# A change to a kernel

A Trainium2 kernel in raw Bass. Each change is traced through the code before it is run; then its result is given, and at the end why.

## The inputs

From the reference program:

~~~python
kernel_name = 'mk_seq_postln_d1_jaxref_r4_9dc92a'
_drawn_inputs = setup_inputs
def setup_inputs(seed: int=0):
    np.random.seed(seed)
    _w = jnp.asarray
    def _L0_attn_setup():
        import jax, jax.numpy as jnp
        import numpy as np
        D_MODEL = 256
        D_STATE = 64
        EXPAND = 2
        D_INNER = D_MODEL * EXPAND
        DT_RANK = 32
        B, L = (4, 1024)
        key = jax.random.key(seed)
        ks = jax.random.split(key, 8)
        s = lambda fan_in: 1.0 / np.sqrt(fan_in)
        return {'x': jax.random.normal(ks[0], (B, L, D_MODEL), dtype=jnp.float32), 'W_in': jax.random.uniform(ks[1], (2 * D_INNER, D_MODEL), minval=-s(D_MODEL), maxval=s(D_MODEL)), 'conv_w': jax.random.uniform(ks[2], (D_INNER, 1, 4), minval=-s(4), maxval=s(4)), 'conv_b': jax.random.uniform(ks[3], (D_INNER,), minval=-s(4), maxval=s(4)), 'W_x': jax.random.uniform(ks[4], (DT_RANK + 2 * D_STATE, D_INNER), minval=-s(D_INNER), maxval=s(D_INNER)), 'W_dt': jax.random.uniform(ks[5], (D_INNER, DT_RANK), minval=-s(DT_RANK), maxval=s(DT_RANK)), 'b_dt': jax.random.uniform(ks[6], (D_INNER,), minval=-s(DT_RANK), maxval=s(DT_RANK)), 'W_out': jax.random.uniform(ks[7], (D_MODEL, D_INNER), minval=-s(D_INNER), maxval=s(D_INNER))}
    _L0_attn_in = _L0_attn_setup()
    def _L0_ffn_setup():
        import jax, jax.numpy as jnp
        import numpy as np
        E = 16
        K = 4
        NG = 4
        TG = 2
        SCALE = 2.5
        NORM_TOPK = True
        H = 256
        I = 128
        SH_I = I * 2
        B, S = (2, 512)
        key = jax.random.key(seed)
        ks = jax.random.split(key, 9)
        def w(k, shape, fan_in):
            return jax.random.normal(k, shape, jnp.float32) * (1.0 / np.sqrt(fan_in))
        return {'hidden_states': jax.random.normal(ks[0], (B, S, H), jnp.float32), 'gate_w': w(ks[1], (E, H), H), 'gate_bias': jnp.zeros((E,), jnp.float32), 'Wg': w(ks[2], (E, I, H), H), 'Wu': w(ks[3], (E, I, H), H), 'Wd': w(ks[4], (E, H, I), I), 'Ws_g': w(ks[5], (SH_I, H), H), 'Ws_u': w(ks[6], (SH_I, H), H), 'Ws_d': w(ks[7], (H, SH_I), SH_I)}
    _L0_ffn_in = _L0_ffn_setup()
    _d = {'L0_attn_x': _L0_attn_in['x'], 'L0_attn_W_in': _L0_attn_in['W_in'], 'L0_attn_conv_w': _L0_attn_in['conv_w'], 'L0_attn_conv_b': _L0_attn_in['conv_b'], 'L0_attn_W_x': _L0_attn_in['W_x'], 'L0_attn_W_dt': _L0_attn_in['W_dt'], 'L0_attn_b_dt': _L0_attn_in['b_dt'], 'L0_attn_W_out': _L0_attn_in['W_out'], 'L0_ffn_gate_w': _L0_ffn_in['gate_w'], 'L0_ffn_gate_bias': _L0_ffn_in['gate_bias'], 'L0_ffn_Wg': _L0_ffn_in['Wg'], 'L0_ffn_Wu': _L0_ffn_in['Wu'], 'L0_ffn_Wd': _L0_ffn_in['Wd'], 'L0_ffn_Ws_g': _L0_ffn_in['Ws_g'], 'L0_ffn_Ws_u': _L0_ffn_in['Ws_u'], 'L0_ffn_Ws_d': _L0_ffn_in['Ws_d']}
    _x0 = _d['L0_attn_x']
    _d['L0_attn_x'] = jax.random.normal(jax.random.fold_in(jax.random.key(seed), 1), (2, 2048, 256), dtype=_x0.dtype)
    del _x0
    return _d
def setup_inputs(seed=0):
    import zlib
    import numpy as np
    out = dict(_drawn_inputs(seed))
    spreads = {'L0_ffn_gate_bias': (0.0, 0.1)}
    factors = {'L0_attn_W_x': 6.592, 'L0_attn_W_dt': 6.322, 'L0_attn_b_dt': 5.03}
    for name, (base, spread) in spreads.items():
        noise = np.random.default_rng([zlib.crc32(name.encode()), seed]).standard_normal(out[name].shape)
        drawn = base * np.exp(spread * noise) if base else spread * noise
        out[name] = jnp.asarray(drawn.astype(out[name].dtype))
    for name, factor in factors.items():
        out[name] = (out[name] * factor).astype(out[name].dtype)
    return out
~~~

## The kernel

This version passes the check below. Parts that the changes do not touch are left out, as marked.

~~~python
import concourse.bass as bass
from concourse import mybir
from contextlib import ExitStack
P = 128
F32 = mybir.dt.float32
F32R = mybir.dt.float32r
BF16 = mybir.dt.bfloat16
I32 = mybir.dt.int32
ALU = mybir.AluOpType
ACT = mybir.ActivationFunctionType
AX_X = mybir.AxisListType.X
EPS = 1e-5
SCALE = 2.5
TOP = 4
# ... lines 15 to 19 left out
def mamba_moe(nc, x_tok, x_T, w_in_T, conv_w, conv_b, w_x_T, w_dt_T, b_dt, w_out_T,
              gate_w_T, gate_bias, wg_T, wu_T, wd_T, ws_g_T, ws_u_T, ws_d_T, out, seq_len):
    N, D = x_tok.shape
    DI = w_in_T.shape[1] // 2
    R = w_dt_T.shape[0]
    TAPS = conv_w.shape[2]
    E, _, I = wg_T.shape
    SH = ws_d_T.shape[0]
    T = 512
    NT = N // T
    SUB = T // P
    KD, KI, KS = D // P, DI // P, SH // P
    NG = 4
    EG = E // NG
    ROW = D + 2 * E
    CAP = N + P
    IDLE = E * CAP
    NTILES = -(-(N * TOP // P + E) // SUB) * SUB
    HALO = TAPS - 1
    x_buf = nc.dram_tensor("x_buf", (IDLE + P, ROW), F32).ap()
    y_buf = nc.dram_tensor("y_buf", (TOP * N, D), F32).ap()
    with ExitStack() as ctx:
# ... lines 42 to 48 left out
        counts = sb("counts", [P, E])
        pad_row = sb("pad_row", [P, ROW])
# ... lines 51 to 60 left out
        pad_at = sb("pad_at", [1, E], I32)
        p0 = ExitStack()
        raw_gu = sb("raw_gu", [P, E, KD, 2 * I], F32, p0)
# ... lines 64 to 69 stand in the diff
        wout = p1sb("wout", [P, KI, D])
        gw = p1sb("gw", [P, KD, E])
        gw_hi, gw_lo = (p1sb(n, [P, KD, E], F32R) for n in ("gw_hi", "gw_lo"))
# ... lines 73 to 78 left out
        keep = p1sb("keep", [P, NT])
        tri = p1sb("tri", [P, P], BF16)
# ... lines 81 to 94 stand in the diff
        sg = p1sb("sg", [P, KS, T])
        sh = p1sb("sh", [P, KS, T])
# ... lines 97 to 106 left out
        cmp_a, cmp_b = p1sb("cmp_a", [P, SUB, NG, NG]), p1sb("cmp_b", [P, SUB, NG, NG])
        gkeep, gpen = p1sb("gkeep", [P, SUB * NG]), p1sb("gpen", [P, SUB * NG])
        top8, pos8 = p1sb("top8", [P, SUB, 8]), p1sb("pos8", [P, SUB, 8])
# ... lines 110 to 117 stand in the diff
        RING = 4
        t_hi, t_lo = ([p2sb(f"{n}{i}", [P, KD, T], F32R) for i in range(2)] for n in ("t_hi", "t_lo"))
# ... lines 120 to 124 left out
        ew_gu_hi, ew_gu_lo = (p2sb(n, [P, E, KD, 2 * I], F32R) for n in ("ew_gu_hi", "ew_gu_lo"))
        ew_d_hi, ew_d_lo = (p2sb(n, [P, E, D], F32R) for n in ("ew_d_hi", "ew_d_lo"))
# ... lines 127 to 139 left out
        win_f = sp[:, :, :].rearrange("p a b -> p (a b)").rearrange("p (k n) -> p k n", k=KD)
        wsgu_f = sh[:, :, :]
        wdt_f = sg[0:2 * R, 0, :]
# ... lines 143 to 154 stand in the diff
            y_used0 y_used1 y_used2 y_used3 y_used4 y_used5 y_used6 y_used7 y_summed
            o_bn o_agg o_norm o_ready o_done stored""".split()
        s = {n: sem(n) for n in names}
        def at_least_alone(eng, name, n):
# ... lines 159 to 161 left out
            eng.wait_ge(s["ones_ready"], 1)
            eng.wait_ge(s[name], n)
        def at_least(eng, name, n):
            if isinstance(n, int) and n <= 0:
                return
            eng.wait_ge(s[name], n)
# ... lines 168 to 172 left out
        def table_values(eng, table, q, most):
            return nc.values_load_multi_w_load_instructions(
                table[0:1, bass.ds(SUB * q, SUB)], engines=(eng.engine,), min_val=0, max_val=most,
                skip_runtime_bounds_check_because="the table is clamped to these bounds")[1]
# ... lines 177 to 180 left out
        def each_quad(eng, iteration):
            def body(j):
                for u in range(RING):
                    iteration(j, u)
            body(0)
# ... lines 186 to 191 stand in the diff
        def _(sp_):
            sp_.dma_start(win_f, w_in_T.rearrange("(k p) n -> p k n", p=P)).then_inc(s["w_in_in"], 16)
            def load_x(t):
                at_least(sp_, "x_hi_done", t)
                at_least(sp_, "x_lo_done", t)
                sp_.dma_start(xT[:, :, :], x_T.rearrange("(k p) n -> p k n", p=P)[:, :, bass.ds(t * T, T)]) \
# ... lines 198 to 204 stand in the diff
            sp_.dma_start(cbias[:, :], conv_b).then_inc(s["consts_in"], 16)
            sp_.dma_start(dtbias[:, :], b_dt).then_inc(s["consts_in"], 16)
            sp_.dma_start(gbias[:, :], gate_bias.to_broadcast([P, E])).then_inc(s["consts_in"], 16)
            for i in range(2):
                sp_.dma_start(wx[:, :, i * R:(i + 1) * R],
                              w_x_T.rearrange("(k p) n -> p k n", p=P)[:, :, 0:R]).then_inc(s["w_x_in"], 16)
                sp_.dma_start(wdt_f[i * R:(i + 1) * R, :], w_dt_T).then_inc(s["w_dt_in"], 16)
            sp_.dma_start(wout[:, :, :], w_out_T.rearrange("(k p) n -> p k n", p=P)).then_inc(s["w_out_in"], 16)
            load_tok(0)
            sp_.dma_start(gw[:, :, :], gate_w_T.rearrange("(k p) n -> p k n", p=P)).then_inc(s["gate_in"], 16)
# ... lines 215 to 217 left out
            sp_.dma_start(wsd[:, :, :], ws_d_T.rearrange("(k p) n -> p k n", p=P)).then_inc(s["w_sd_in"], 16)
            load_x(1)
            for e in range(E):
                for i, w in enumerate((wg_T, wu_T)):
                    sp_.dma_start(raw_gu[:, e, :, i * I:(i + 1) * I],
                                  w[e, :, :].rearrange("(k p) i -> p k i", p=P)).then_inc(s["raw_in"], 16)
                sp_.dma_start(raw_d[:, e, :], wd_T[e, :, :]).then_inc(s["raw_in"], 16)
            with sp_.Fori(1, NT - 1) as t:
                load_x(t + 1)
                load_tok(t)
# ... lines 228 to 239 stand in the diff
                for i, first in enumerate(table_values(sp_, tile_at, q, IDLE)):
                    sp_.dma_start(tiles_in[:, slot, i, :], x_buf[bass.ds(first, P), :]) \
# ... lines 242 to 245 left out
            def load_results(j):
                for u in range(YR):
                    at_least(sp_, f"y_used{u}", j)
                    sp_.dma_start(y_in[u][:, :, :], y_buf.rearrange("(k n p) d -> p n k d", k=TOP, p=P)
                                  [:, bass.ds(YR * j + u, 1), :, :].squeeze(1)).then_inc(s[f"y_in{u}"], 16)
# ... lines 251 to 255 left out
        def _(pool):
# ... lines 257 to 274 left out
                               allow_small_or_imprecise_dtypes=True).then_inc(s["const_ready"], 1)
            nc.gpsimd.iota(tile_no[:, :], pattern=[[P, TC]], base=0, channel_multiplier=1,
# ... lines 277 to 282 stand in the diff
                    at_least(pool, "s1_evac", 2 * KI * t + KI + c + 1)
                    if c == 0:
                        at_least(pool, "wout_mm", 2 * t)
                    nc.gpsimd.tensor_tensor(m[:, c, :], xc[:, c, :], zs[:, c, :], ALU.mult).then_inc(s["m_done"], 1)
            def x_low(t):
                at_least(pool, "x_hi_done", t + 1)
# ... lines 289 to 295 stand in the diff
                    for k in range(TOP):
                        nc.gpsimd.indirect_dma_start(
                            out=x_buf, out_offset=bass.IndirectOffsetOnAxis(ap=row_id[:, b, k:k + 1], axis=0),
                            in_=row[:, b, :], in_offset=None).then_inc(s["sent"], 16)
            x_low(0)
# ... lines 301 to 306 stand in the diff
                if not first:
                    send(t - 1)
            tile(0, first=True)
# ... lines 310 to 317 stand in the diff
                at_least_alone(pool, "y_half1", q + 1)
                at_least_alone(pool, "y_id_done", SUB * (q + 1))
# ... lines 320 to 335 left out
        def _(pe):
            def in_proj(t, chunks):
                for j in chunks:
# ... lines 339 to 346 left out
                    mm.then_inc(s["s1_mm"], 1)
            def dt_in(t):
# ... lines 349 to 352 left out
                mm.then_inc(s["wx_mm"], 1)
# ... lines 354 to 363 left out
            def out_proj(t):
                at_least(pe, "y_done", KI * (t + 1))
                for b in range(SUB):
# ... lines 367 to 369 left out
                    if b % 2:
                        mm.then_inc(s["wout_mm"], 1)
            def transposes(t):
                for b in range(SUB):
                    at_least(pe, "x1_done", SUB * t + b + 1)
                    for k in range(KD):
                        mm = pe.transpose(psum[:, 4 + k, b * P:(b + 1) * P], x1[:, b, k * P:(k + 1) * P], ident[:, :])
                mm.then_inc(s["xt_mm"], 1)
# ... lines 378 to 398 left out
            def ranks(t):
                at_least(pe, "sel_done", t + 1)
                at_least(pe, "routed", t)
                for b in range(SUB):
                    o = psum[:, 3, (SUB + b) * E:(SUB + b + 1) * E]
                    pe.matmul(o, tri[:, :], sel16[:, b, :], start=True, stop=b == 0)
                    for q in range(b):
                        pe.matmul(o, ones[:, :], sel16[:, q, :], start=False, stop=q == b - 1)
                for b in range(SUB):
                    mm = pe.matmul(psum[:, 3, 2 * SUB * E:(2 * SUB + 1) * E], ones[:, :], sel16[:, b, :],
                                   start=b == 0, stop=b == SUB - 1)
                mm.then_inc(s["rank_mm"], 1)
            def shared_down(t):
                at_least(pe, "h_done", KS * (t + 1))
                for b in range(SUB):
# ... lines 414 to 416 left out
                    if b % 2:
                        mm.then_inc(s["sd_mm"], 1)
            def tile(t, first=False, last=False):
# ... lines 420 to 427 left out
                out_proj(t)
                if not last:
# ... lines 430 to 440 stand in the diff
            pe.wait_ge(s["win_h"], 1)
            pe.wait_ge(s["win_l"], 1)
# ... lines 443 to 455 left out
            pe.wait_ge(s["wsgu_l"], 1)
# ... lines 457 to 470 left out
            mm.then_inc(s["table_mm"], 1)
# ... lines 472 to 496 left out
            def turn_act(j, u):
# ... lines 498 to 501 left out
                    mm = pe.transpose(psum[:, 4, i * P:(i + 1) * P], e_act[:, i, :], ident[:, :])
# ... lines 503 to 508 stand in the diff
                for i, e in enumerate(experts):
                    o = psum[:, 6 + i // 2, (i % 2) * D:(i % 2 + 1) * D]
                    r = slice(i * P, (i + 1) * P)
# ... lines 512 to 517 left out
            def iteration(j, u):
# ... lines 519 to 524 left out
                    experts = tile_experts(q + 1)
# ... lines 526 to 536 stand in the diff
        @block.scalar
        def _(act):
            A = nc.scalar.activation
            def split_x(t):
                at_least(act, "xT_in", 16 * (t + 1))
                at_least(act, "s1_mm", 2 * KI * t)
                A(x_hi[:, :, :], xT[:, :, :], ACT.Copy).then_inc(s["x_hi_done"], 1)
            def conv_in(t, chunks):
                for c in chunks:
                    at_least(act, "s1_mm", 2 * KI * t + c + 1)
                    at_least(act, "halo_done", t + 1)
                    at_least(act, "m_done", KI * t)
                    at_least(act, "wx_mm", t)
# ... lines 550 to 563 stand in the diff
                at_least(act, "wdt_mm", KI * t)
                A(dt[:, :], psum[0:2 * R, 2, :], ACT.Copy).then_inc(s["dt_hi"], 1)
            def exps(t, chunks):
                for c in chunks:
                    at_least(act, "wdt_mm", KI * t + c + 1)
                    at_least(act, "y_done", KI * t)
                    A(sp[:, c, :], psum[:, 4 + c % 2, :], ACT.Exp, bias=dtbias[:, c:c + 1]).then_inc(s["exp_done"], 1)
            def logs(t, chunks):
                for c in chunks:
                    at_least(act, "exp_clamped", KI * t + c + 1)
                    A(sp[:, c, :], sp[:, c, :], ACT.Ln, bias=1.0).then_inc(s["ln_done"], 1)
            def x1T_high(t):
                at_least(act, "xt_mm", t + 1)
                at_least(act, "sgu_mm", KS * t)
                A(x1T_hi[:, :, :], psum[:, 4:4 + KD, :], ACT.Copy).then_inc(s["x1T_h"], 1)
            def gate_exp(t):
                at_least(act, "gate_mm", t + 1)
                A(score[:, :, :], psum[:, 3, 0:SUB * E].rearrange("p (b e) -> p b e", e=E), ACT.Exp,
# ... lines 582 to 593 stand in the diff
                    conv_in(t + 1, range(0, 2))
                logs(t, range(0, 2))
# ... lines 596 to 613 stand in the diff
                    dt_high(t + 1)
# ... lines 615 to 618 left out
            A(win_hi[:, :, :], win_f, ACT.Copy).then_inc(s["win_h"], 1)
# ... lines 620 to 625 left out
            A(wdt_hi[:, :], wdt_f, ACT.Copy).then_inc(s["wdt_h"], 1)
            dt_high(0)
            act.wait_ge(s["gate_in"], 16)
            A(gw_hi[:, :, :], gw[:, :, :], ACT.Copy).then_inc(s["gw_h"], 1)
            act.wait_ge(s["w_sgu_in"], 32)
# ... lines 631 to 636 stand in the diff
            tile(1)
            with act.Fori(2, NT - 2) as t:
# ... lines 639 to 654 stand in the diff
                at_least(act, "gu_mm", q - 1)
                A(t_hi[par][:, k, :], psum[:, 2 + k, :], ACT.Copy).then_inc(s["t_h"], 1)
# ... lines 657 to 662 left out
            def act_high(j, u):
# ... lines 664 to 666 left out
                A(a_hi[:, :], psum[:, 4, :], ACT.Copy).then_inc(s["a_h"], 1)
# ... lines 668 to 673 left out
            def iteration(j, u):
                gate_silu(j, u)
                if u + 2 < quads_left(j):
                    for k in range(KD):
                        x_high(j, u + 2, k)
# ... lines 679 to 685 stand in the diff
            each_quad(act, iteration)
# ... lines 687 to 700 left out
        def _(dve):
            V = nc.vector
            def f32(ap):
                return ap.bitcast(F32)
            def inverse_root(v, neg_half, half_bits, y, h, name, n):
# ... lines 706 to 710 left out
                V.tensor_scalar(neg_half, v, -0.5, None, ALU.mult).then_inc(s[name], 1)
# ... lines 712 to 714 left out
                for i in range(NEWTON):
                    then(V.tensor_tensor(h, y, y, ALU.mult))
                    then(V.tensor_tensor(h, h, neg_half, ALU.mult))
# ... lines 718 to 738 stand in the diff
                 .then_inc(s["dt_lo"], 1)
            def clamp(t, chunks):
                for c in chunks:
                    at_least(dve, "exp_done", KI * t + c + 1)
                    V.tensor_scalar(sp[:, c, :], sp[:, c, :], EXP_MAX, None, ALU.min).then_inc(s["exp_clamped"], 1)
            def softplus(t, chunks):
                for c in chunks:
                    at_least(dve, "ln_done", KI * t + c + 1)
                    V.scalar_tensor_tensor(sp[:, c, :], psum[:, 4 + c % 2, :], dtbias[:, c:c + 1], sp[:, c, :],
                                           ALU.add, ALU.max).then_inc(s["sp_done"], 1)
                for c in chunks:
                    at_least(dve, "sp_done", KI * t + c + 1)
                    at_least(dve, "m_done", KI * t + c + 1)
                    V.tensor_tensor(m[:, c, :], m[:, c, :], sp[:, c, :], ALU.mult).then_inc(s["y_done"], 1)
            def layer_norm(t):
# ... lines 754 to 756 left out
                for h in range(2):
                    at_least(dve, "wout_mm", 2 * t + h + 1)
                    V.scalar_tensor_tensor(x1[:, 2 * h:2 * h + 2, :], xtok[:, 2 * h:2 * h + 2, :], 2.0,
                                           psum[:, 4 + h, :].rearrange("p (b d) -> p b d", d=D),
                                           ALU.mult, ALU.add).then_inc(s["ln_in"], 1)
# ... lines 762 to 769 left out
                V.tensor_scalar(var[:, :], mv[:, :, 1], EPS, None, ALU.add).then_inc(s["norm_step"], 1)
                dve.wait_ge(s["norm_step"], n + 1)
                inverse_root(var[:, :], neg_half[:, :], half_bits[:, :], rstd[:, :], newton[:, :], "norm_step", n + 1)
                for b in range(SUB):
                    V.tensor_scalar(x1[:, b, :], x1[:, b, :], mv[:, b, 0:1], rstd[:, b:b + 1],
                                    ALU.subtract, ALU.mult).then_inc(s["x1_done"], 1)
            def x1T_low(t):
                at_least(dve, "x1T_h", t + 1)
                V.tensor_tensor(x1T_lo[:, :, :], psum[:, 4:4 + KD, :], f32(x1T_hi[:, :, :]), ALU.subtract) \
# ... lines 779 to 784 stand in the diff
                for h in range(2):
                    at_least(dve, "sd_mm", 2 * t + h + 1)
# ... lines 787 to 799 left out
            def route(t):
                done[0] = 0
                dve.wait_ge(s["gate_exp"], t + 1)
                step(V.tensor_scalar(flat(sfc[:, :, :]), flat(score[:, :, :]), 1.0, None, ALU.add), t)
                step(V.reciprocal(flat(score[:, :, :]), flat(sfc[:, :, :])), t)
                step(V.tensor_tensor(sfc[:, :, :], score[:, :, :],
                                     gbias[:, :].unsqueeze(1).to_broadcast([P, SUB, E]), ALU.add), t)
                grp = flat(sfc[:, :, :]).rearrange("p (g j k) -> p g j k", j=2, k=2)
                mx, mn = (v[:, :, :, :].rearrange("p b g k -> p (b g) k") for v in (pmx, pmn))
                step(V.tensor_tensor(mx, grp[:, :, 0, :], grp[:, :, 1, :], ALU.max), t, False)
                step(V.tensor_tensor(mn, grp[:, :, 0, :], grp[:, :, 1, :], ALU.min), t)
                step(V.tensor_tensor(g1[:, :], mx[:, :, 0], mx[:, :, 1], ALU.max), t, False)
                step(V.tensor_tensor(g2[:, :], mx[:, :, 0], mx[:, :, 1], ALU.min), t, False)
                step(V.tensor_tensor(g3[:, :], mn[:, :, 0], mn[:, :, 1], ALU.max), t)
                step(V.tensor_tensor(g2[:, :], g2[:, :], g3[:, :], ALU.max), t)
                step(V.tensor_tensor(gsc[:, :], g1[:, :], g2[:, :], ALU.add), t)
                gs = gsc[:, :].rearrange("p (b g) -> p b g", g=NG)
                one, other = (gs.unsqueeze(a).to_broadcast([P, SUB, NG, NG]) for a in (3, 2))
                ca, cb = (v[:, :, :, :] for v in (cmp_a, cmp_b))
                step(V.tensor_tensor(ca, other, one, ALU.is_gt), t, False)
                step(V.tensor_tensor(cb, other, one, ALU.is_equal), t)
                step(V.tensor_tensor(cb, cb, before[:, :, :].unsqueeze(1).to_broadcast([P, SUB, NG, NG]), ALU.mult), t)
                step(V.tensor_tensor(ca, ca, cb, ALU.add), t)
                step(V.tensor_reduce(g1[:, :], ca.rearrange("p b g k -> p (b g) k"), axis=AX_X, op=ALU.add), t)
                step(V.tensor_scalar(gkeep[:, :], g1[:, :], float(GROUPS_KEPT), None, ALU.is_lt), t)
                step(V.tensor_scalar(gpen[:, :], gkeep[:, :], 1.0, LOWEST, ALU.subtract, ALU.mult), t, False)
                pk = picked[:, :, :].rearrange("p b (g j) -> p (b g) j", j=EG)
                sf = sfc[:, :, :].rearrange("p b (g j) -> p (b g) j", j=EG)
                step(V.tensor_tensor(pk, sf, gkeep[:, :].unsqueeze(2).to_broadcast([P, SUB * NG, EG]), ALU.mult), t)
                step(V.tensor_tensor(pk, pk, gpen[:, :].unsqueeze(2).to_broadcast([P, SUB * NG, EG]), ALU.add),
# ... lines 830 to 836 stand in the diff
                step(V.tensor_reduce(nabove[:, :], above[:, :, :], axis=AX_X, op=ALU.add), t, False)
                step(V.tensor_tensor_scan(flat(posn[:, :, :]), flat(block_start[:, :, :]), flat(equal[:, :, :]), 0.0,
                                          ALU.mult, ALU.add), t)
                step(V.tensor_tensor(posn[:, :, :], posn[:, :, :],
                                     nabove[:, :].unsqueeze(2).to_broadcast([P, SUB, E]), ALU.add), t)
                step(V.scalar_tensor_tensor(posn[:, :, :], posn[:, :, :], float(TOP), equal[:, :, :],
                                            ALU.is_le, ALU.mult), t)
                step(V.tensor_tensor(sel[:, :, :], posn[:, :, :], above[:, :, :], ALU.add), t)
                V.tensor_copy(sel16[:, :, :], sel[:, :, :]).then_inc(s["sel_done"], 1)
                step(V.tensor_tensor(wsel[:, :, :], score[:, :, :], sel[:, :, :], ALU.mult), t, False)
                step(V.tensor_tensor_scan(flat(slots[:, :, :]), flat(ones_f[:, :, :]), flat(sel[:, :, :]), 0.0,
                                          ALU.mult, ALU.add), t)
# ... lines 849 to 855 stand in the diff
                step(V.scalar_tensor_tensor(row[:, :, D + E:ROW], slots[:, :, :], float(N),
# ... lines 857 to 863 stand in the diff
                                     ALU.add), t)
                step(V.tensor_tensor(counts[:, :], counts[:, :], psum[:, 3, 2 * SUB * E:(2 * SUB + 1) * E],
                                     ALU.add), t)
                step(V.scalar_tensor_tensor(posn[:, :, :], posn[:, :, :], 1.0, sel[:, :, :],
                                            ALU.add, ALU.mult), t, alone=True)
                for b in range(SUB):
                    step(V.max(pos8[:, b, :], posn[:, b, :]), t, b == SUB - 1)
                V.tensor_scalar(row_id[:, :, :], pos8[:, :, 0:TOP], 1.0, None, ALU.subtract).then_inc(s["routed"], 1)
                assert done[0] == STEPS, done[0]
            def table():
                n = [0]
                def then(ins):
# ... lines 876 to 882 stand in the diff
                then(V.tensor_copy(ends[0][:, 8:8 + E], ntile_i[:, :]))
                then(V.tensor_scalar(row_step[:, :], ends[0][:, 8:8 + E], -float(P), float(CAP), ALU.mult, ALU.add))
                for i, d in enumerate((1, 2, 4, 8)):
                    a, b = ends[(0, 1, 2, 1)[i]], ends[(1, 2, 1, 2)[i]]
                    then(V.tensor_tensor(b[:, 8:8 + E], a[:, 8:8 + E], a[:, 8 - d:8 - d + E], ALU.add))
                S2 = [P, TC, E]
                then(V.tensor_tensor(is_past[:, :, :], tile_no[:, :].unsqueeze(2).to_broadcast(S2),
                                     ends[2][:, 8:8 + E].unsqueeze(1).to_broadcast(S2), ALU.is_ge))
                then(V.tensor_tensor(past_step[:, :, :], is_past[:, :, :],
                                     row_step[:, :].unsqueeze(1).to_broadcast(S2), ALU.mult))
                then(V.tensor_reduce(tile_ef[:, :], is_past[:, :, :], axis=AX_X, op=ALU.add))
                then(V.tensor_scalar(tile_ef[:, :], tile_ef[:, :], float(E - 1), None, ALU.min))
                then(V.tensor_reduce(tile_row[:, :], past_step[:, :, :], axis=AX_X, op=ALU.add))
# ... lines 896 to 906 stand in the diff
                softplus(t, range(0, 2))
# ... lines 908 to 925 stand in the diff
                x1T_low(t)
                if not first:
                    residual(t - 1)
            dve.wait_ge(s["win_h"], 1)
            V.tensor_tensor(win_lo[:, :, :], win_f, f32(win_hi[:, :, :]), ALU.subtract).then_inc(s["win_l"], 1)
            V.memset(keep[:, :], 1.0).then_inc(s["keep_one"], 1)
            V.memset(xs[:, :, T:T + HALO], 0.0).then_inc(s["keep_one"], 1)
# ... lines 933 to 945 left out
            V.tensor_tensor(wdt_lo[:, :], wdt_f[0:R, :], f32(wdt_hi[0:R, :]), ALU.subtract).then_inc(s["wdt_l"], 1)
            dt_low(0)
            dve.wait_ge(s["gw_h"], 1)
            V.tensor_tensor(gw_lo[:, :, :], gw[:, :, :], f32(gw_hi[:, :, :]), ALU.subtract).then_inc(s["gw_l"], 1)
            dve.wait_ge(s["wsgu_h"], 1)
            V.tensor_tensor(wsgu_lo[:, :, :], wsgu_f, f32(wsgu_hi[:, :, :]), ALU.subtract).then_inc(s["wsgu_l"], 1)
# ... lines 952 to 956 left out
            with dve.Fori(2, NT - 2) as t:
                tile(t)
# ... lines 959 to 981 stand in the diff
                q, slot, turn, par = quad(j, u)
                at_least(dve, "t_h", KD * q + k + 1)
                V.tensor_tensor(t_lo[par][:, k, :], psum[:, 2 + k, :], f32(t_hi[par][:, k, :]), ALU.subtract) \
                 .then_inc(s["t_l"], 1)
            def weigh(j, u):
# ... lines 987 to 991 left out
                for i, e in enumerate(experts):
                    V.scalar_tensor_tensor(e_act[:, i, :], g_act[:, i, :], tiles_in[:, slot, i, bass.ds(D + e, 1)],
                                           up[:, i, I:2 * I], ALU.mult, ALU.mult).then_inc(s["e_mul"], 1)
# ... lines 995 to 1001 left out
            def act_low(j, u):
                q, slot, turn, par = quad(j, u)
                at_least(dve, "a_h", q + 1)
                V.tensor_tensor(a_lo[:, :], psum[:, 4, :], f32(a_hi[:, :]), ALU.subtract).then_inc(s["a_l"], 1)
# ... lines 1006 to 1025 left out
            def sums(j, h):
                g = 2 * j + h
                x2 = [res[:, bass.ds(SUB * g + i, 1), :].squeeze(1) for i in range(SUB)]
                for i in range(SUB):
                    y = y_in[h * SUB + i]
                    at_least(dve, "y_paired", SUB * g + i + 1)
                    V.tensor_tensor(y[:, 0, :], y[:, 0, :], y[:, 1, :], ALU.add).then_inc(s["y_summed"], 1)
# ... lines 1033 to 1042 left out
            def norm(j, h):
# ... lines 1044 to 1046 left out
                V.tensor_scalar(o_var[:, :], o_mv[:, :, 1], EPS, None, ALU.add).then_inc(s["o_norm"], 1)
# ... lines 1048 to 1101 left out
~~~

## The check

Each version is built for the chip and then run in the instruction-level simulator with its race detector on. The run must end, and the outputs must be finite and agree with the reference within bounds. A version can fail by a data race, a semaphore race, a deadlock, NaN or inf, wrong values, a read of memory that it has not written, or a refusal by the build. The simulator fills memory that was never written with NaN and refuses most reads of bytes that still belong to an earlier tile.

## Change 1, to the kernel above

~~~diff
--- before.py
+++ after.py
@@ -64,6 +64,13 @@
         raw_d = sb("raw_d", [P, E, D], F32, p0)
         p1sb = lambda name, shape, dt=F32: sb(name, shape, dt, p0)
         win_hi, win_lo = (p1sb(n, [P, KD, 2 * DI], F32R) for n in ("win_hi", "win_lo"))
+        xT = p1sb("xT", [P, KD, T])
+        x_hi, x_lo = (p1sb(n, [P, KD, T], F32R) for n in ("x_hi", "x_lo"))
+        xs = p1sb("xs", [P, KI, HALO + T])
+        xc = p1sb("xc", [P, KI, T])
+        zs = p1sb("zs", [P, KI, T])
+        m = p1sb("m", [P, KI, T])
+        sp = p1sb("sp", [P, KI, T])
         wx = p1sb("wx", [P, KI, 2 * R])
         wdt_hi = p1sb("wdt_hi", [2 * R, DI], F32R)
         wdt_lo = p1sb("wdt_lo", [R, DI], F32R)
@@ -81,14 +88,6 @@
         ones = p1sb("ones", [P, P], BF16)
         before = p1sb("before", [P, NG, NG])
         tok_row = p1sb("tok_row", [P, SUB])
-        xT = p1sb("xT", [P, KD, T])
-        x_hi, x_lo = (p1sb(n, [P, KD, T], F32R) for n in ("x_hi", "x_lo"))
-        xtok = p1sb("xtok", [P, SUB, D])
-        xs = p1sb("xs", [P, KI, HALO + T])
-        xc = p1sb("xc", [P, KI, T])
-        zs = p1sb("zs", [P, KI, T])
-        m = p1sb("m", [P, KI, T])
-        sp = p1sb("sp", [P, KI, T])
         dt = p1sb("dt", [2 * R, T], F32R)
         x1 = p1sb("x1", [P, SUB, D])
         x1T_hi, x1T_lo = (p1sb(n, [P, KD, T], F32R) for n in ("x1T_hi", "x1T_lo"))
@@ -110,8 +109,9 @@
         nabove, wsum = p1sb("nabove", [P, SUB]), p1sb("wsum", [P, SUB])
         slots, ones_f = p1sb("slots", S3), p1sb("ones_f", S3)
         block_start = p1sb("block_start", S3)
-        row = p1sb("row", [P, SUB, ROW])
-        row_id = p1sb("row_id", [P, SUB, TOP], I32)
+        row, row_end = p1sb("row", [P, SUB, ROW]), p1sb("row_end", [P, SUB, ROW])
+        xtok = row_end[:, :, 0:D]
+        row_id, row_id_end = (p1sb(n, [P, SUB, TOP], I32) for n in ("row_id", "row_id_end"))
         p0.close()
         p2 = ctx.enter_context(ExitStack())
         p2sb = lambda name, shape, dt=F32: sb(name, shape, dt, p2)
@@ -143,12 +143,12 @@
         names = """w_in_in w_x_in w_dt_in w_out_in gate_in w_sgu_in w_sd_in consts_in
             win_h win_l wdt_h wdt_l gw_h gw_l wsgu_h wsgu_l
             ones_ready keep_one keep_ready pre_zero id_zero id_ready tri_one tri_ready before_one before_ready const_ready
-            xT_in xtok_in x_hi_done x_lo_done s1_mm s1_evac halo_done conv_step xc_done m_done
+            xT_in xtok_in x_hi_done x_lo_done s1_mm s1_evac halo_done conv_step tap_done conv_step_pool xc_done m_done
             wx_mm dt_hi dt_lo wdt_mm exp_done exp_clamped ln_done sp_done y_done
             wout_mm ln_in bn bn_mv norm_step x1_done x1_twice xt_mm x1T_h x1T_l
             gate_mm gate_exp route_step sel_done rank_mm routed row_x sent
             sgu_mm ssilu h_done sd_mm res_done
-            raw_in table_step table_mm table_done pad_ready pads_out ew_hi ew_lo
+            raw_in table_step table_mm table_done pad_at_done pad_ready pads_out ew_hi ew_lo ew_lo_pool
             tile_in0 tile_in1 tile_in2 tile_in3 t_mm t_h t_l gu_mm g_silu e_mul at_mm a_h a_l y_mm
             y_half0 y_half1 y_id_done y_sent0 y_sent1
             y_in0 y_in1 y_in2 y_in3 y_in4 y_in5 y_in6 y_in7 y_paired
@@ -186,6 +186,18 @@
             with eng.Fori(1, NQ // RING - 1) as j:
                 body(j)
             body(NQ // RING - 1)
+        PART = E // 4
+        gu_parts = [slice(i * PART, (i + 1) * PART) for i in range(4)]
+        d_parts = [slice(0, E // 2), slice(E // 2, E)]
+        GU_POOL = 2
+        CONV_DVE = KI // 2
+        STEPS_DVE, STEPS_POOL = HALO * CONV_DVE, HALO * (KI - CONV_DVE)
+        tap_out = [sg[:, 0, :], sg[:, 1, :], sh[:, 0, :], sh[:, 1, :], zs[:, 2, :], zs[:, 3, :]]
+        assert len(tap_out) == STEPS_POOL
+        def tap_added(eng, t, n):
+            if isinstance(t, int) and not 0 < t < NT:
+                return
+            at_least(eng, "conv_step_pool", STEPS_POOL * t + n)
         block = ctx.enter_context(nc.Block())
         taps = cw_taps
         @block.sync
@@ -198,7 +210,7 @@
                    .then_inc(s["xT_in"], 16)
             def load_tok(t):
                 at_least(sp_, "ln_in", 2 * t)
-                sp_.dma_start(xtok[:, :, :], x_tok.rearrange("(n p) d -> p n d", p=P)[:, bass.ds(t * SUB, SUB), :]) \
+                sp_.dma_start(xtok, x_tok.rearrange("(n p) d -> p n d", p=P)[:, bass.ds(t * SUB, SUB), :]) \
                    .then_inc(s["xtok_in"], 16)
             load_x(0)
             sp_.dma_start(cw_taps[:, :, :], conv_w).then_inc(s["consts_in"], 16)
@@ -228,12 +240,14 @@
             load_tok(NT - 1)
             at_least(sp_, "pad_ready", 1)
             sp_.dma_start(x_buf[IDLE:IDLE + P, :], pad_row[:, :]).then_inc(s["pads_out"], 16)
-            at_least(sp_, "table_done", 3)
-            for e in range(E):
-                first = sp_.value_load(pad_at[0:1, e:e + 1], min_val=0, max_val=IDLE)
-                sp_.dma_start(x_buf[bass.ds(first, P), :], pad_row[:, :]).then_inc(s["pads_out"], 16)
+            at_least(sp_, "pad_at_done", 1)
+            for g in range(NG):
+                firsts = table_values(sp_, pad_at, g, IDLE)
+                for first in firsts:
+                    sp_.dma_start(x_buf[bass.ds(first, P), :], pad_row[:, :]).then_inc(s["pads_out"], 16)
             at_least(sp_, "pads_out", 16 * (E + 1))
             at_least(sp_, "sent", 16 * SUB * TOP * NT)
+            at_least(sp_, "table_done", 2)
             def load_tiles(j, u):
                 q, slot, turn, _ = quad(j, u)
                 at_least(sp_, "y_id_done", SUB * (q - RING + 1))
@@ -277,6 +291,14 @@
                            allow_small_or_imprecise_dtypes=True).then_inc(s["const_ready"], 1)
             nc.gpsimd.memset(pad_row[:, 0:D + E], 0.0)
             nc.gpsimd.memset(pad_row[:, D + E:ROW], float(TOP * N)).then_inc(s["pad_ready"], 1)
+            def conv(t):
+                for n in range(STEPS_POOL):
+                    c = CONV_DVE + n // HALO
+                    at_least(pool, "tap_done", STEPS_POOL * (t - 1) + n + 1)
+                    if n % HALO:
+                        tap_added(pool, t, n)
+                    nc.gpsimd.tensor_tensor(xc[:, c, :], xc[:, c, :], tap_out[n], ALU.add) \
+                             .then_inc(s["conv_step_pool"], 1)
             def gate_product(t):
                 for c in range(KI):
                     at_least(pool, "xc_done", KI * t + c + 1)
@@ -289,7 +311,7 @@
                 at_least(pool, "s1_mm", 2 * KI * t)
                 nc.gpsimd.tensor_tensor(x_lo[:, :, :], xT[:, :, :], x_hi[:, :, :].bitcast(F32), ALU.subtract) \
                          .then_inc(s["x_lo_done"], 1)
-            def send(t):
+            def send(t, row=row, row_id=row_id):
                 at_least_alone(pool, "routed", t + 1)
                 at_least_alone(pool, "row_x", t + 1)
                 for b in range(SUB):
@@ -301,6 +323,7 @@
             gate_product(0)
             x_low(1)
             def tile(t, first=False, more=True):
+                conv(t + 1)
                 gate_product(t + 1)
                 if more:
                     x_low(t + 2)
@@ -310,8 +333,13 @@
             with pool.Fori(1, NT - 2) as t:
                 tile(t)
             tile(NT - 2, more=False)
+            for i in range(GU_POOL):
+                r = gu_parts[i]
+                at_least(pool, "ew_hi", i + 1)
+                nc.gpsimd.tensor_tensor(ew_gu_lo[:, r, :, :], raw_gu[:, r, :, :], ew_gu_hi[:, r, :, :].bitcast(F32),
+                                        ALU.subtract).then_inc(s["ew_lo_pool"], 1)
             send(NT - 2)
-            send(NT - 1)
+            send(NT - 1, row_end, row_id_end)
             def send_results(j, u):
                 q, slot, turn, par = quad(j, u)
                 at_least_alone(pool, "y_half0", q + 1)
@@ -430,11 +458,13 @@
                     in_proj(t + 1, range(KI + 2, 2 * KI))
                 if not first:
                     shared_up(t - 1, 1)
+                if not first and not last:
+                    ranks(t - 1)
                 if not last:
                     dt_in(t + 1)
-                if not first:
+                transposes(t)
+                if last:
                     ranks(t - 1)
-                transposes(t)
                 if not first:
                     shared_down(t - 1)
                 gate(t)
@@ -503,6 +533,8 @@
                 mm.then_inc(s["at_mm"], 1)
             def down(j, u, experts):
                 q, slot, turn, par = quad(j, u)
+                if isinstance(q, int):
+                    at_least(pe, "ew_lo", len(gu_parts) - GU_POOL + len(d_parts))
                 at_least(pe, "a_l", q + 1)
                 at_least(pe, "y_half0", q)
                 at_least(pe, "y_half1", q)
@@ -526,11 +558,12 @@
                 turn_act(j, u)
                 if u + 1 < left:
                     gate_up(j, u + 1, experts)
-            at_least(pe, "table_done", 3)
+            at_least(pe, "table_done", 2)
             at_least(pe, "res_done", 2 * NT)
             turn_x(0, 0)
             turn_x(0, 1)
-            at_least(pe, "ew_lo", 3)
+            at_least(pe, "ew_lo", len(gu_parts) - GU_POOL)
+            at_least(pe, "ew_lo_pool", GU_POOL)
             gate_up(0, 0, tile_experts(0))
             each_quad(pe, iteration)
             down(NQ // RING - 1, RING - 1, tile_experts(NQ - 1))
@@ -550,14 +583,26 @@
                     A(xs[:, c, HALO:HALO + T], psum[:, c % 2, :], ACT.Copy)
                     A(xc[:, c, :], psum[:, c % 2, :], ACT.Identity, bias=cbias[:, c:c + 1],
                       scale=taps[:, c, HALO:HALO + 1]).then_inc(s["s1_evac"], 1)
+            def taps_out(t):
+                for n in range(STEPS_POOL):
+                    c, k = CONV_DVE + n // HALO, n % HALO
+                    at_least(act, "m_done", KI * t)
+                    at_least(act, "h_done", KS * (t - 1))
+                    at_least(act, "sd_mm", 2 * (t - 1))
+                    A(tap_out[n], xs[:, c, k:k + T], ACT.Copy, scale=taps[:, c, k:k + 1]).then_inc(s["tap_done"], 1)
             def silu_z(t, chunks):
                 for c in chunks:
+                    if c >= 2:
+                        tap_added(act, t, len(tap_out) - KI + c + 1)
                     at_least(act, "s1_mm", 2 * KI * t + KI + c + 1)
                     at_least(act, "m_done", KI * t)
                     A(zs[:, c, :], psum[:, c % 2, :], ACT.Silu).then_inc(s["s1_evac"], 1)
             def silu_xc(t):
                 for c in range(KI):
-                    at_least(act, "conv_step", KI * HALO * t + HALO * (c + 1))
+                    if c < CONV_DVE:
+                        at_least(act, "conv_step", STEPS_DVE * t + HALO * (c + 1))
+                    else:
+                        at_least(act, "conv_step_pool", STEPS_POOL * t + HALO * (c - CONV_DVE + 1))
                     A(xc[:, c, :], xc[:, c, :], ACT.Silu).then_inc(s["xc_done"], 1)
             def dt_high(t):
                 at_least(act, "wx_mm", t + 1)
@@ -582,12 +627,20 @@
                   scale=-1.0).then_inc(s["gate_exp"], 1)
             def shared_silu(t, i):
                 at_least(act, "sgu_mm", KS * t + i + 1)
+                tap_added(act, t + 2, i + 1)
                 A(sg[:, i, :], psum[:, 6, :], ACT.Silu).then_inc(s["ssilu"], 1)
-            def copy_row(t):
+            def copy_row(t, row=row):
                 at_least(act, "x1_done", SUB * (t + 1))
-                at_least(act, "sent", 16 * SUB * TOP * t)
+                if row is not row_end:
+                    at_least(act, "sent", 16 * SUB * TOP * t)
                 A(row[:, :, 0:D], x1[:, :, :], ACT.Copy).then_inc(s["row_x"], 1)
                 A(res[:, bass.ds(t * SUB, SUB), :], x1[:, :, :], ACT.Copy, scale=2.0).then_inc(s["x1_twice"], 1)
+            def weights_high(i):
+                at_least(act, "raw_in", 16 * 3 * E)
+                at_least(act, "s1_mm", 2 * KI * NT)
+                at_least(act, "m_done", KI * NT)
+                at_least(act, "wx_mm", NT)
+                A(ew_gu_hi[:, gu_parts[i], :, :], raw_gu[:, gu_parts[i], :, :], ACT.Copy).then_inc(s["ew_hi"], 1)
             def tile(t, first=False, last=False, more=True):
                 exps(t, range(0, 2))
                 if not last:
@@ -596,18 +649,28 @@
                 if not last:
                     conv_in(t + 1, range(2, KI))
                 exps(t, range(2, KI))
+                if not last:
+                    taps_out(t + 1)
                 logs(t, range(2, KI))
+                if last:
+                    weights_high(0)
                 if not first:
                     shared_silu(t - 1, 0)
+                if last:
+                    weights_high(1)
                 if not last:
                     silu_z(t + 1, range(0, 2))
                 if not first:
                     copy_row(t - 1)
+                if last:
+                    weights_high(2)
                 if not last:
                     silu_xc(t + 1)
                     silu_z(t + 1, range(2, KI))
                 if not first:
                     shared_silu(t - 1, 1)
+                if last:
+                    weights_high(3)
                 if more:
                     split_x(t + 2)
                 if not last:
@@ -631,6 +694,7 @@
             A(wsgu_hi[:, :, :], wsgu_f, ACT.Copy).then_inc(s["wsgu_h"], 1)
             act.wait_ge(s["win_l"], 1)
             act.wait_ge(s["wdt_l"], 1)
+            act.wait_ge(s["wsgu_l"], 1)
             split_x(1)
             nc.scalar.preload_act_table_set("natural_log_exp_and_others")
             tile(0, first=True)
@@ -639,16 +703,12 @@
                 tile(t)
             tile(NT - 2, more=False)
             tile(NT - 1, last=True, more=False)
-            copy_row(NT - 1)
-            for i in range(KS):
-                shared_silu(NT - 1, i)
-            at_least(act, "raw_in", 16 * 3 * E)
+            shared_silu(NT - 1, 0)
+            copy_row(NT - 1, row_end)
+            shared_silu(NT - 1, 1)
             at_least(act, "res_done", 2 * NT)
-            at_least(act, "m_done", KI * NT)
-            for h in range(2):
-                r = slice(h * E // 2, (h + 1) * E // 2)
-                A(ew_gu_hi[:, r, :, :], raw_gu[:, r, :, :], ACT.Copy).then_inc(s["ew_hi"], 1)
-            A(ew_d_hi[:, :, :], raw_d[:, :, :], ACT.Copy).then_inc(s["ew_hi"], 1)
+            for r in d_parts:
+                A(ew_d_hi[:, r, :], raw_d[:, r, :], ACT.Copy).then_inc(s["ew_hi"], 1)
             def x_high(j, u, k):
                 q, slot, turn, par = quad(j, u)
                 at_least(act, "t_mm", KD * q + k + 1)
@@ -679,7 +739,8 @@
                 if not is_first(j, u):
                     result(j, u - 1)
                 act_high(j, u)
-            at_least(act, "ew_lo", 3)
+            at_least(act, "ew_lo", len(gu_parts) - GU_POOL)
+            at_least(act, "ew_lo_pool", GU_POOL)
             for u in range(2):
                 for k in range(KD):
                     x_high(0, u, k)
@@ -718,21 +779,24 @@
                     then(V.scalar_tensor_tensor(y, h, 1.5, y, ALU.add, ALU.mult))
                 return n
             def halo(t):
-                at_least(dve, "conv_step", KI * HALO * t)
+                at_least(dve, "conv_step", STEPS_DVE * t)
+                at_least(dve, "conv_step_pool", STEPS_POOL * t)
                 at_least(dve, "s1_evac", 2 * KI * (t - 1) + KI)
                 V.tensor_scalar(xs[:, :, 0:HALO], xs[:, :, T:T + HALO], keep[:, bass.ds(t, 1)], None, ALU.mult) \
                  .then_inc(s["halo_done"], 1)
             def conv(t, chunks):
                 for c in chunks:
                     for k in range(HALO):
-                        n = KI * HALO * t + HALO * c + k
+                        n = STEPS_DVE * t + HALO * c + k
                         if k == 0:
                             at_least(dve, "s1_evac", 2 * KI * t + c + 1)
                             at_least(dve, "halo_done", t + 1)
+                        elif c < CONV_DVE:
+                            at_least(dve, "conv_step", n)
                         else:
-                            at_least(dve, "conv_step", n)
+                            at_least(dve, "conv_step_pool", n - STEPS_DVE)
                         V.scalar_tensor_tensor(xc[:, c, :], xs[:, c, k:k + T], taps[:, c, k:k + 1], xc[:, c, :],
-                                               ALU.mult, ALU.add).then_inc(s["conv_step"], 1)
+                                               ALU.mult, ALU.add).then_inc(s["conv_step"] if c < CONV_DVE else s["conv_step_pool"], 1)
             def dt_low(t):
                 at_least(dve, "dt_hi", t + 1)
                 V.tensor_tensor(dt[R:2 * R, :], psum[R:2 * R, 2, :], f32(dt[R:2 * R, :]), ALU.subtract) \
@@ -779,6 +843,7 @@
                  .then_inc(s["x1T_l"], 1)
             def shared_act(t, i):
                 at_least(dve, "ssilu", KS * t + i + 1)
+                tap_added(dve, t + 2, KS + i + 1)
                 at_least(dve, "sd_mm", 2 * t)
                 V.tensor_tensor(sh[:, i, :], sg[:, i, :], psum[:, 7, :], ALU.mult).then_inc(s["h_done"], 1)
             def residual(t):
@@ -830,7 +895,7 @@
                      t, alone=True)
                 for b in range(SUB):
                     step(V.max(top8[:, b, :], picked[:, b, :]), t, b == SUB - 1)
-            def choose(t):
+            def choose(t, row=row):
                 fourth = top8[:, :, TOP - 1:TOP].to_broadcast([P, SUB, E])
                 step(V.tensor_tensor(above[:, :, :], picked[:, :, :], fourth, ALU.is_gt), t, False)
                 step(V.tensor_tensor(equal[:, :, :], picked[:, :, :], fourth, ALU.is_equal), t)
@@ -849,7 +914,8 @@
                 step(V.tensor_reduce(wsum[:, :], wsel[:, :, :], axis=AX_X, op=ALU.add), t)
                 step(V.tensor_scalar(wsum[:, :], wsum[:, :], 1e-20, None, ALU.add), t)
                 step(V.reciprocal(nabove[:, :], wsum[:, :]), t)
-                at_least(dve, "sent", 16 * SUB * TOP * t)
+                if row is not row_end:
+                    at_least(dve, "sent", 16 * SUB * TOP * t)
                 step(V.scalar_tensor_tensor(row[:, :, D:D + E], wsel[:, :, :], SCALE,
                                             nabove[:, :].unsqueeze(2).to_broadcast([P, SUB, E]),
                                             ALU.mult, ALU.mult), t, False)
@@ -857,7 +923,7 @@
                                             tok_row[:, :].unsqueeze(2).to_broadcast([P, SUB, E]),
                                             ALU.mult, ALU.add), t)
                 step(V.tensor_scalar(tok_row[:, :], tok_row[:, :], float(T), None, ALU.add), t)
-            def place(t):
+            def place(t, row_id=row_id):
                 dve.wait_ge(s["rank_mm"], t + 1)
                 rank = psum[:, 3, SUB * E:2 * SUB * E].rearrange("p (b e) -> p b e", e=E)
                 step(V.tensor_tensor(posn[:, :, :], rank, counts[:, :].unsqueeze(1).to_broadcast([P, SUB, E]),
@@ -876,7 +942,7 @@
                     n[0] += 1
                     ins.then_inc(s["table_step"], 1)
                     dve.wait_ge(s["table_step"], n[0])
-                V.tensor_copy(pad_at[:, :], counts[0:1, :]).then_inc(s["table_done"], 1)
+                V.tensor_copy(pad_at[:, :], counts[0:1, :]).then_inc(s["pad_at_done"], 1)
                 then(V.tensor_tensor(ntile[:, :], counts[:, :], region[:, :], ALU.subtract))
                 then(V.tensor_scalar(ntile_i[:, :], ntile[:, :], float(P - 1), None, ALU.add))
                 then(V.tensor_scalar(ntile_i[:, :], ntile_i[:, :], P.bit_length() - 1, None, ALU.arith_shift_right))
@@ -896,11 +962,15 @@
                 then(V.scalar_tensor_tensor(tile_row[:, :], tile_no[:, :], float(P), tile_row[:, :], ALU.mult, ALU.add))
                 then(V.tensor_scalar(tile_row[:, :], tile_row[:, :], float(IDLE), None, ALU.min))
                 assert n[0] == TABLE_STEPS, n[0]
+            def weights_low(i):
+                at_least(dve, "ew_hi", i + 1)
+                at_least(dve, "wout_mm", 2 * NT)
+                r = gu_parts[i]
+                V.tensor_tensor(ew_gu_lo[:, r, :, :], raw_gu[:, r, :, :], f32(ew_gu_hi[:, r, :, :]), ALU.subtract) \
+                 .then_inc(s["ew_lo"], 1)
             def tile(t, first=False, last=False, more=True):
                 if not last:
                     halo(t + 1)
-                if not first:
-                    route(t - 1)
                 clamp(t, range(0, 2))
                 if not last:
                     conv(t + 1, range(0, 1))
@@ -908,18 +978,17 @@
                 if not last:
                     conv(t + 1, range(1, 2))
                 clamp(t, range(2, KI))
-                if not last:
-                    conv(t + 1, range(2, 3))
                 softplus(t, range(2, KI))
                 if not first:
                     shared_act(t - 1, 0)
-                if not last:
-                    conv(t + 1, range(3, KI))
-                if not first:
-                    choose(t - 1)
+                    route(t - 1)
+                    if not last:
+                        choose(t - 1)
                 layer_norm(t)
                 if not first:
                     shared_act(t - 1, 1)
+                    if last:
+                        choose(t - 1)
                     place(t - 1)
                 if not last:
                     dt_low(t + 1)
@@ -959,23 +1028,21 @@
             tile(NT - 2, more=False)
             tile(NT - 1, last=True, more=False)
             route(NT - 1)
-            choose(NT - 1)
+            choose(NT - 1, row_end)
+            place(NT - 1, row_id_end)
+            table()
             shared_act(NT - 1, 0)
-            place(NT - 1)
-            table()
+            for i in range(GU_POOL, len(gu_parts)):
+                weights_low(i)
             shared_act(NT - 1, 1)
             residual(NT - 1)
             at_least(dve, "table_mm", 1)
             V.tensor_copy(tile_e[:, :], psum[0:1, 3, 0:NTILES]).then_inc(s["table_done"], 1)
             V.tensor_copy(tile_at[:, :], psum[0:1, 3, NTILES:2 * NTILES]).then_inc(s["table_done"], 1)
-            for h in range(2):
-                r = slice(h * E // 2, (h + 1) * E // 2)
-                at_least(dve, "ew_hi", h + 1)
-                V.tensor_tensor(ew_gu_lo[:, r, :, :], raw_gu[:, r, :, :], f32(ew_gu_hi[:, r, :, :]), ALU.subtract) \
+            for i, r in enumerate(d_parts):
+                at_least(dve, "ew_hi", len(gu_parts) + i + 1)
+                V.tensor_tensor(ew_d_lo[:, r, :], raw_d[:, r, :], f32(ew_d_hi[:, r, :]), ALU.subtract) \
                  .then_inc(s["ew_lo"], 1)
-            at_least(dve, "ew_hi", 3)
-            V.tensor_tensor(ew_d_lo[:, :, :], raw_d[:, :, :], f32(ew_d_hi[:, :, :]), ALU.subtract) \
-             .then_inc(s["ew_lo"], 1)
             def tile_experts(q):
                 return table_values(dve, tile_e, q, E - 1)
             def x_low(j, u, k):
~~~

### Trace

1. The hunks in order.
   - SBUF order in `p0`: `xT`, `x_hi`/`x_lo`, `xs`, `xc`, `zs`, `m`, `sp` move to just after `win_lo`. `xtok` becomes a view of the new `row_end`; `row_id_end` is new.
   - Semaphores: `tap_done`, `conv_step_pool`, `pad_at_done`, `ew_lo_pool` are new.
   - Constants: `PART`, `gu_parts`, `d_parts`, `GU_POOL`, `CONV_DVE`, `STEPS_DVE`, `STEPS_POOL`, `tap_out`, `tap_added`.
   - SP: the `xtok` load, pad rows through `table_values`, and `table_done` 2.
   - Pool: `conv`, `send` with row arguments, and a low part of the gate/up weights.
   - PE: `ranks` moves ahead of `dt_in`; `down` and the expert start wait on new weight counts.
   - ACT: `taps_out`, waits in `silu_z`, `silu_xc` and `shared_silu`, `copy_row` with an argument, `weights_high`, a new tail.
   - DVE: `halo` and `conv` counts, a wait in `shared_act`, `route`/`choose` moved, `weights_low`, a new tail.

2. Constants. N = 2·2048 = 4096, T = 512, so NT = 8. DI = 512 gives KI = 4; SH = 256 gives KS = 2; E = 16; SUB = 4. HALO = 3, CONV_DVE = 2, STEPS_DVE = STEPS_POOL = 6. `tap_out` has six entries: sg0, sg1, sh0, sh1, zs2, zs3. The assert holds.

3. Two engines increment `conv_step_pool`: can a wait be met by the wrong one? For tile 0, DVE's `conv` on chunks 2 and 3 would count 6 (its call site is in left-out lines). Pool's first increment comes from `conv(1)`, behind `at_least(pool, "tap_done", STEPS_POOL * (t - 1) + n + 1)`, which is 1. `taps_out(1)` first waits `m_done` KI·1 = 4. That needs `xc_done` 4, and the last `silu_xc(0)` waits `conv_step_pool` 3·2 = 6. Pool's increments therefore follow all of DVE's. Within DVE, c = 2, k = 1 gives n = 7 and a wait for 7−6 = 1, the right number.

4. Pool `conv(1)`: steps n = 1, 2, 4, 5 wait `conv_step_pool` 6+n, which covers the previous add to the same `xc` chunk. n = 3 starts chunk 3 and has no earlier add to wait for. The `xc` base from `conv_in(1)` precedes `taps_out(1)` on ACT, and the Trainium skill's PSUM page gives ScalarE's queue as strict FIFO. `silu_xc(1)` waits 6·1+3 = 9 for chunk 2 and 12 for chunk 3. These match.

5. `taps_out(1)` writes `sg` and `sh`, where `wdt_f` and `wsgu_f` live. Are those still being read? ACT now waits `wdt_l` and the added `wsgu_l` before `tile(0, first=True)`. DVE's low splits were the last readers, so this is closed.

6. First trip of `taps_out`, from ACT `tile(0)`: argument t = 1.
   - `m_done` KI·1 = 4: Pool's prologue `gate_product(0)` supplies it.
   - `h_done` KS·0 = 0 and `sd_mm` 0: `at_least` returns.
   The six taps go out and tile 0 can go on. `shared_silu` is not called, since `if not first` guards it.

7. Second trip, from ACT `tile(1)`: argument t = 2.
   - `m_done` 8: `gate_product(1)` in Pool `tile(0)` supplies it.
   - `at_least(act, "h_done", KS * (t - 1))` is a wait for 2.
   - `at_least(act, "sd_mm", 2 * (t - 1))` is a wait for 2.
   Who makes `h_done` 2? The printed increment is in DVE's `shared_act(t, i)`. DVE `tile(0)` calls none; DVE `tile(1)` calls `shared_act(0, 0)` and `shared_act(0, 1)`, so 2 is reached only after both.

8. What do these need? `shared_act(0, 0)` begins with `at_least(dve, "ssilu", KS * t + i + 1)`, a wait for 1. `ssilu` is incremented in `shared_silu`. ACT's tile order is `exps`, `conv_in`, `logs`, `conv_in`, `exps`, `taps_out(t + 1)`, `logs(t, range(2, KI))`, `shared_silu(t - 1, 0)`. So `shared_silu(0, 0)` stands behind `taps_out(2)` on the same queue, and `shared_silu(0, 1)` further behind.

9. Could a left-out line supply `ssilu` earlier? Lines 615 to 618 end ACT's tile, and the prologue is partly hidden. An extra increment there would shift counts that the unchanged protocol fixes at KS per tile, and tile 0's shared projection is produced by `shared_up(t - 1, ...)` in PE `tile(1)`. PE's `shared_down(0)` waits `h_done` KS·1 = 2, confirming that 2 means tile 0's shared activations are finished. Nothing printed offers another producer.

10. The cycle: ACT at `taps_out(2)` waits `h_done` ≥ 2; DVE `shared_act(0, 0)` waits `ssilu` ≥ 1; the ACT instruction giving it is behind the waiting one. `sd_mm` ≥ 2 closes the same cycle through `shared_down(0)`, which needs `h_done` 2. A middle trip behaves alike: `tile(4)` calls `taps_out(5)`, waits `h_done` 8, while only `shared_act` up to tile 2 (count 6) can be done.

11. Is there a reading under which (t − 1) is reachable? `shared_silu(t)` calls `tap_added(act, t + 2, i + 1)`, so shared tile 0 expects the taps of tile 2 to be written and consumed first. That agrees with the queue order and contradicts taps that wait for shared tile 0 to finish. The two waits oppose each other.

12. Remaining places.
    - `halo(t)` waits `conv_step` 6t and `conv_step_pool` 6t, covering chunk totals. `tap_added(dve, t + 2, KS + i + 1)` releases sh0 after 3 adds and sh1 after 4, right. `silu_z` for c = 2 waits 6−4+3 = 5 (zs2), c = 3 waits 6 (zs3), right.
    - `xtok` over `row_end`: `copy_row(7, row_end)` follows `x1_done` 32, after the last `xtok` read.
    - Early `ew_gu_hi` writes wait on `s1_mm`, `m_done` and `wx_mm`; its exact address depends on left-out lines 120 to 124.
    - `ew_lo` totals 2 + 2 = 4, which equals `down`'s wait 4−2+2.

13. Weighing. The cycle in step 10 uses printed lines and holds on every schedule, in tile 1, long before the overlaid weight writes at the last tile. Tile 0 shows no race in the new conv path. The address overlap of the weight parts stays possible but would come much later. The forecast is that ACT, DVE and PE stop for ever in tile 1.

Verdict before the run: it deadlocks (chance of passing: 4 in 100).

### Result

The version failed with a data race.

~~~text
RaceCondition: Single-core race (core 0)
READ(xs) without proper synchronization with prior op WRITE(xs) which is Activation instruction #32, but this READ is only synchronized with Activation instructions through #31.
Prior Instruction I-4470 : ACT Activation wait:S[wx_mm]>=1 out=[dt.float32@xs_set+1033:[[2060, 128], [1, 512]]] in=[dt.float32@psum_set:[[4096, 128], [1, 512]], 0, 1, 0] func=ActivationFunctionType.Copy 
Current Instruction I-4483 : ACT Activation wait:S[m_done]>=4 out=[dt.float32@sg_set:[[1024, 128], [1, 512]]] in=[dt.float32@xs_set+1030:[[2060, 128], [1, 512]], 0, dt.float32@cw_taps_set+8:[[16, 128], [1, 1]], 0] func=ActivationFunctionType.Copy  update:S[tap_done]++1
~~~

## Trying a fix

The prior op I-4470 is `conv_in`'s bare `A(xs[...], ..., ACT.Copy)`: xs offset 1033 is 2·515+3, chunk 2. I-4483 reads from 1030, so it is `taps_out(1)` with n = 0. Its only live wait, `m_done` >= 4, reaches only older Activation work, and the READ is synchronized with Activation instructions only through #31. Queue order does not finish the copy's write before the read. The next Activation in `conv_in` carries `s1_evac`; DVE's `conv` counts it as 2·KI·t + c + 1. `taps_out` needs that same wait, which also covers the `xc` base behind `tap_done`. Step 10's cycle remains behind the race. `taps_out(t)` follows shared tile t−3 and precedes t−2, so its reuse waits on `h_done` and `sd_mm` must count t−2 tiles; `tap_added` protects the other direction.

~~~diff
--- before.py
+++ after.py
@@ -588,6 +588,7 @@
                     c, k = CONV_DVE + n // HALO, n % HALO
                     at_least(act, "m_done", KI * t)
-                    at_least(act, "h_done", KS * (t - 1))
-                    at_least(act, "sd_mm", 2 * (t - 1))
+                    at_least(act, "s1_evac", 2 * KI * t + c + 1)
+                    at_least(act, "h_done", KS * (t - 2))
+                    at_least(act, "sd_mm", 2 * (t - 2))
                     A(tap_out[n], xs[:, c, k:k + T], ACT.Copy, scale=taps[:, c, k:k + 1]).then_inc(s["tap_done"], 1)
             def silu_z(t, chunks):
~~~

`s1_evac` 11 and 12 in `taps_out(1)` come from `conv_in(1)` ahead of it, so the new wait cannot block. `taps_out(2)` no longer waits for shared tile 0; `taps_out(3)` waits for `h_done` 2 and `sd_mm` 2, supplied in tile 1. The last readers of `sg` and `sh` remain covered. Remaining risks are the early overlaid weights and the DVE tail, where `place` now precedes `shared_act(NT - 1, 0)`, against a partly hidden PE tail. A pass is more likely than not. Chance of passing: 77 in 100.

The patched version passed the check.

The run confirms that the added `s1_evac` wait and the two lowered waits together pass the check; the patched version was not run on a chip. The patch cures the race by an ordering the read needs, and lets `taps_out` run ahead of the shared tile two behind it. No run tested the `t - 2` lines alone, so they rest on the printed code. Every part of the change is kept. The lines of the race are printed; that no left-out line raises `ssilu` earlier is inferred, as in step 9.

## Why change 1 failed

The rule comes from the message: an ACT read after an ACT write needs a wait or an explicit drain between them, since queue order does not count. Before the change, ACT did not read `xs` in the printed code; DVE's `conv` read it behind `s1_evac`.

Chip: unclear. The Trainium skill's VectorE page measures stale same-engine reads, including a ScalarE accumulator output used as the next operand, and one intervening DVE operation removed them. Here the `xc` activation of chunk 2, two of chunk 3 and two `exps` stand between.

The trace in hindsight. Step 4 missed the fault. For Pool's read of the `xc` base it argued from "the Trainium skill's PSUM page gives ScalarE's queue as strict FIFO", and that read does wait, on the `tap_done` of a later activation. It looked only at the `xc` base, never at the `xs` operand of `taps_out`, which ACT itself reads with no wait that covers the copy. Step 6 is right that the printed waits let the six taps issue, but it too did not ask whether their input was ordered. Step 13 then wrote "Tile 0 shows no race in the new conv path", which is false.

The cycle of steps 7 to 10 stands by the code. It was not reached, since the race comes one tile earlier, so the forecast of step 13 and the verdict name a fault that the failing run did not show. The patched version does not have it and ran to the end.

To carry over. When a change gives an engine a read of a buffer it also writes, find the wait or the explicit drain that covers that write; FIFO issue on the engine does not close it. Look for this in the first trip even after a deadlock is found in a later one.
